# A change to a kernel

A Trainium2 kernel in raw Bass. Each change is traced through the code before it is run; then its result is given, and at the end why.

## The inputs

From the reference program:

~~~python
kernel_name = 'mk_sandwich_d1_jaxref_r4_cadaa4'
_drawn_inputs = setup_inputs
def setup_inputs(seed: int=0):
    np.random.seed(seed)
    _w = jnp.asarray
    def _L0_attn_setup():
        import math
        import jax, jax.numpy as jnp
        import numpy as np
        D_MODEL = 512
        NUM_HEADS = 16
        D_HEAD = D_MODEL // NUM_HEADS
        THETA = 10000.0
        def _rope_tables(seq_len, d_head):
            idx = jnp.arange(0, d_head, 2, dtype=jnp.float32)
            inv_freq = THETA ** (-idx / d_head)
            angles = jnp.arange(seq_len, dtype=jnp.float32)[:, None] * inv_freq[None, :]
            return (jnp.cos(angles), jnp.sin(angles))
        def _apply_rope(x, cos, sin):
            B, H, S, d = x.shape
            xp = x.reshape(B, H, S, d // 2, 2)
            xe, xo = (xp[..., 0], xp[..., 1])
            rot = jnp.stack([xe * cos - xo * sin, xe * sin + xo * cos], axis=-1)
            return rot.reshape(B, H, S, d)
        key = jax.random.key(seed)
        k_x, k_q, k_k, k_v, k_o = jax.random.split(key, 5)
        std = math.sqrt(2.0 / (D_MODEL + D_MODEL))
        x = jax.random.normal(k_x, (4, 512, D_MODEL), dtype=jnp.float32)
        Wq = jax.random.normal(k_q, (D_MODEL, D_MODEL), dtype=jnp.float32) * std
        Wk = jax.random.normal(k_k, (D_MODEL, D_MODEL), dtype=jnp.float32) * std
        Wv = jax.random.normal(k_v, (D_MODEL, D_MODEL), dtype=jnp.float32) * std
        Wo = jax.random.normal(k_o, (D_MODEL, D_MODEL), dtype=jnp.float32) * std
        return {'x': x, 'Wq': Wq, 'Wk': Wk, 'Wv': Wv, 'Wo': Wo}
    _L0_attn_in = _L0_attn_setup()
    def _L0_ffn_setup():
        import jax, jax.numpy as jnp
        import numpy as np
        E = 64
        K = 8
        D = 512
        F = 128
        FS = 128
        key = jax.random.key(seed)
        ks = jax.random.split(key, 9)
        s = 0.02
        return {'x': jax.random.normal(ks[0], (2, 256, D), jnp.float32), 'router_w': jax.random.normal(ks[1], (E, D), jnp.float32) * s, 'Wg': jax.random.normal(ks[2], (E, F, D), jnp.float32) * s, 'Wu': jax.random.normal(ks[3], (E, F, D), jnp.float32) * s, 'Wd': jax.random.normal(ks[4], (E, D, F), jnp.float32) * s, 'Wsg': jax.random.normal(ks[5], (FS, D), jnp.float32) * s, 'Wsu': jax.random.normal(ks[6], (FS, D), jnp.float32) * s, 'Wsd': jax.random.normal(ks[7], (D, FS), jnp.float32) * s, 'Wse': jax.random.normal(ks[8], (1, D), jnp.float32) * s}
    _L0_ffn_in = _L0_ffn_setup()
    _d = {'L0_attn_x': _L0_attn_in['x'], 'L0_attn_Wq': _L0_attn_in['Wq'], 'L0_attn_Wk': _L0_attn_in['Wk'], 'L0_attn_Wv': _L0_attn_in['Wv'], 'L0_attn_Wo': _L0_attn_in['Wo'], 'L0_ffn_router_w': _L0_ffn_in['router_w'], 'L0_ffn_Wg': _L0_ffn_in['Wg'], 'L0_ffn_Wu': _L0_ffn_in['Wu'], 'L0_ffn_Wd': _L0_ffn_in['Wd'], 'L0_ffn_Wsg': _L0_ffn_in['Wsg'], 'L0_ffn_Wsu': _L0_ffn_in['Wsu'], 'L0_ffn_Wsd': _L0_ffn_in['Wsd'], 'L0_ffn_Wse': _L0_ffn_in['Wse']}
    _x0 = _d['L0_attn_x']
    _d['L0_attn_x'] = jax.random.normal(jax.random.fold_in(jax.random.key(seed), 1), (4, 512, 512), dtype=_x0.dtype)
    del _x0
    return _d
def setup_inputs(seed=0):
    import zlib
    import numpy as np
    out = dict(_drawn_inputs(seed))
    spreads = {}
    factors = {}
    for name, (base, spread) in spreads.items():
        noise = np.random.default_rng([zlib.crc32(name.encode()), seed]).standard_normal(out[name].shape)
        drawn = base * np.exp(spread * noise) if base else spread * noise
        out[name] = jnp.asarray(drawn.astype(out[name].dtype))
    for name, factor in factors.items():
        out[name] = (out[name] * factor).astype(out[name].dtype)
    return out
~~~

## The kernel

This version passes the check below. Parts that the changes do not touch are left out, as marked.

~~~python
from contextlib import ExitStack
import numpy as np
import concourse.bass as bass
from concourse import mybir
FP32 = mybir.dt.float32
FP16 = mybir.dt.float16
INT32 = mybir.dt.int32
ACT = mybir.ActivationFunctionType
ALU = mybir.AluOpType
AX = mybir.AxisListType
P = 128
B, S, D = 4, 512, 512
H, DH = 16, 32
E, K, F = 64, 8, 128
THETA = 10000.0
EPS = 1e-5
TB = S // P
TILES = B * TB
DC = D // P
HG = P // DH
G = H // HG
QKV = 3 * P
GATEUP = 2 * F
MASKED = -1.0e38
SCALE = float(DH) ** -0.5
WCOLS = DC * GATEUP + D
NW = 8
XROW = D + E
HIGH = (B * S * K + E * (P - 1)) // P + 1
RING = 16
STEPPED = tuple(m for m in range(B * S // P * K) if m % 2 == 1)
DEEP = 6
TABLES = 3
COLS = HIGH + 2 * DEEP
LATE = 3
EARLY = TILES - LATE
HEAD = DEEP + 2
FILL_A = {3: 0, 4: 1, 5: 3, 6: 4, 7: 6, 8: 8, 9: 9, 10: 11, 11: 12, 12: 14}
FILL_B = {4: 2, 6: 5, 7: 7, 9: 10, 11: 13, 12: 15}
BLOCKS = G * TB
ATT = B * BLOCKS
LEAD_PROJ = 4
LEAD_QKT = 2
ON_ACT = 3
FIRST_STEPS = [("xt", 0), ("xt", 1), ("proj", 0), ("xt", 2), ("proj", 1), ("xt", 3), ("proj", 2), ("qkt", 0),
               ("proj", 3), ("qkt", 1)]
NOWHERE = TABLES * B * S
SUM_ON_PE = tuple(i for i in range(TILES) if i not in (0, 3, 5, 8, 10, 13, 15))
NORM_X_AT = (BLOCKS - 6, BLOCKS - 5, BLOCKS - 3, BLOCKS - 2)
def sandwich_kernel(nc, x, wqkv, wo, router, experts, rope, mask, ident, before, ones, upto, below,
                    steps, count, token, out):
    ctx = ExitStack()
    with ctx:
        def sb(name, shape, dtype=FP32):
            return ctx.enter_context(nc.sbuf_tensor(name, shape, dtype))
        def sem(name):
            return ctx.enter_context(nc.semaphore(name))
# ... lines 58 to 118 left out
        earlier = qkv_all[:, 1024:2048 + E].rearrange("p (t e) -> p t e", e=E)
# ... lines 120 to 145 left out
        def table_of(q):
            return (q + 1) % TABLES
        def sums_of(i):
            return sums[i // TB][:, i % TB, :, :]
        neg_max = sb("neg_max", [P, 4])
        den = sb("den", [P, 4])
        x2_rows = nc.dram_tensor("x2_rows", (B * S, XROW), FP32).ap()
        all_sums = nc.dram_tensor("sum_rows", (TABLES * B * S, D), FP32).ap()
        sum_rows = [all_sums[p * B * S:(p + 1) * B * S, :] for p in range(TABLES)]
        all_sums_v = all_sums.rearrange("(s t p) d -> p t s d", s=TABLES, p=P)
        ps = ctx.enter_context(nc.psum_tensor("ps", [P, 8, 512], FP32))
# ... lines 157 to 164 left out
        NIN = 14
# ... lines 166 to 174 left out
        s_xn = sem("s_xn")
        s_xt_ps = sem("s_xt_ps")
        s_xt = sem("s_xt")
        s_qkv_ps = sem("s_qkv_ps")
        s_qkv = sem("s_qkv")
# ... lines 180 to 261 left out
        s_out = sem("s_out")
        s_x2d = [sem(f"s_x2d{p}") for p in range(2)]
        s_combd = sem("s_combd")
        s_ysh = sem("s_ysh")
        s_wl = [sem(f"s_wl{r}") for r in range(NW)]
        s_ws = sem("s_ws")
        s_gather = [sem(f"s_gather{q}") for q in range(DEEP)]
        s_scatter = [sem(f"s_scatter{p}") for p in range(TABLES)]
        s_sums = [sem(f"s_sums{i}") for i in range(TILES)]
        def sum_bank(i):
            return ps[:, 4 + SUM_ON_PE.index(i) % 4, :]
        block = ctx.enter_context(nc.Block())
        x_v = x.rearrange("(t p) d -> p t d", p=P)
        out_v = out.rearrange("(t p) d -> p t d", p=P)
        sums_v = [r.rearrange("(t p) d -> p t d", p=P) for r in sum_rows]
        x2_v = x2_rows.rearrange("(t p) d -> p t d", p=P)
        LOADS = [(ident_sb[:, :], ident), (rope_sb[:, :, :], rope),
                 (mask_sb[:, :], mask), (wo_sb[:, :, :], wo), (router_sb[:, :, :], router),
                 (before_sb[:, :], before), (ones_sb[:, :], ones), (upto_sb[:, :], upto), (below_sb[:, :], below),
                 (steps_sb[:, :], steps), (count_sb[:, :], count), (token_sb[:, :], token)]
        I_IDENT, I_ROPE, I_MASK, I_WO, I_ROUTER, I_BEFORE, I_ONES, I_UPTO, I_BELOW, I_STEPS, I_COUNT, I_TOKEN, I_WQKV,\
            I_WQKV0 = range(NIN)
        def every_batch(eng, body):
            with eng.Fori(0, B - 1) as b:
                body(b, False)
            body(B - 1, True)
        @block.sync
        def _(sp):
            sp.dma_start(x_sb[:, 0, :], x_v[:, 0, :]).then_inc(s_x0[0], 16)
            sp.dma_start(ident_sb[:, :], ident).then_inc(s_in[I_IDENT], 16)
            sp.dma_start(x_sb[:, 1, :], x_v[:, 1, :]).then_inc(s_x0[1], 16)
            sp.dma_start(wqkv_sb[:, :, 0, :], wqkv[:, :, 0, :]).then_inc(s_in[I_WQKV0], 16)
            for t in range(2, TB):
                sp.dma_start(x_sb[:, t, :], x_v[:, t, :]).then_inc(s_x0[t], 16)
            sp.dma_start(*LOADS[I_ROPE]).then_inc(s_in[I_ROPE], 16)
            for b in range(1, B):
                sp.dma_start(x_sb[:, b * TB:(b + 1) * TB, :], x_v[:, b * TB:(b + 1) * TB, :]).then_inc(s_xin[b], 16)
            sp.dma_start(*LOADS[I_MASK]).then_inc(s_in[I_MASK], 16)
            sp.dma_start(wqkv_sb[:, :, 1, :], wqkv[:, :, 1, :]).then_inc(s_wqkv1, 16)
            sp.dma_start(wqkv_sb[:, :, 2:G, :], wqkv[:, :, 2:G, :]).then_inc(s_in[I_WQKV], 16)
            for i in range(I_WO, len(LOADS)):
                sp.dma_start(*LOADS[i]).then_inc(s_in[i], 16)
            sp.wait_ge(s_attn, ATT)
            for r in range(NW - 1):
                sp.dma_start(w_ring[:, r, :], experts[r]).then_inc(s_wl[r], 16)
            sp.dma_start(w_ring[:, NW - 1, :], experts[E]).then_inc(s_ws, 16)
            for i in range(TILES):
                sp.wait_ge(s_x2, i + 1)
                sp.dma_start(x2_v[:, i, 0:D], xn[:, i % 2, :]).then_inc(s_x2d[i % 2], 16)
            sp.wait_ge(s_comb, 1)
            with nc.allow_non_contiguous_dma(reason="64 weights beside each row"):
                sp.dma_start(x2_v[:, :, D:XROW], prob_e).then_inc(s_combd, 16)
            for r in range(NW - 1):
                sp.wait_ge(s_wl[r], 16)
                sp.sem_inc(s_ready, 1)
            def keep_shared(lo, hi):
                sp.wait_ge(s_sy, hi)
                sp.dma_start(sums_v[0][:, lo:hi, :], y_shared[:, lo:hi, :]).then_inc(s_ysh, 16)
            sp.wait_ge(s_scatter[0], 32)
            keep_shared(0, 6)
            keep_shared(6, EARLY)
            sp.wait_ge(s_sdn, TILES)
            sp.dma_start(w_ring[:, NW - 1, :], experts[NW - 1]).then_inc(s_wl[NW - 1], 16)
            keep_shared(EARLY, TILES)
            sp.wait_ge(s_wl[NW - 1], 16)
            sp.sem_inc(s_ready, 1)
            sp.wait_ge(s_tables, 4)
            with sp.Fori(0, E // NW - 1) as j:
                for r in range(NW):
                    end = sp.value_load(ends_i[0:1, bass.ts(j * NW + r, 1)], min_val=1, max_val=HIGH)
                    sp.wait_ge(s_dn, end)
                    sp.dma_start(w_ring[:, r, :], experts[j * NW + (r + NW)]).then_inc(s_wl[r], 16)
                    if r >= 2:
                        sp.wait_ge(s_wl[r - 2], (j + 2) * 16)
                        sp.sem_inc(s_ready, 1)
                for r in range(NW - 2, NW):
                    sp.wait_ge(s_wl[r], (j + 2) * 16)
                    sp.sem_inc(s_ready, 1)
            sp.wait_ge(s_routed, 1)
            for i in range(TILES):
                sp.dma_start(sums_of(i), all_sums_v[:, i, :, :]).then_inc(s_sums[i], 16)
            for i in range(TILES):
                sp.wait_ge(s_fin, i + 1)
                sp.dma_start(out_v[:, i, :], x_sb[:, i, :]).then_inc(s_out, 16)
            sp.wait_ge(s_out, 16 * TILES)
        @block.gpsimd
        def _(pool):
            def rope_tile(n, g, t):
                src = qkv[:, g % 2, t, 0:2 * P]
                pair = src.rearrange("p (h j e) -> p h j e", h=2 * HG, e=2)
                sin_pair = rope_sin[:, :].rearrange("p (h j e) -> p h j e", h=2 * HG, e=2)
                heads = src.rearrange("p (h d) -> p h d", h=2 * HG)
                cos = rope_sb[:, t, 0:DH].rearrange("p (o d) -> p o d", o=1).broadcast_to([P, 2 * HG, DH])
                nsin = rope_sb[:, t, DH:DH + 16].rearrange("p (o d) -> p o d", o=1).broadcast_to([P, 2 * HG, 16])
                psin = rope_sb[:, t, DH + 16:DH + 32].rearrange("p (o d) -> p o d", o=1).broadcast_to([P, 2 * HG, 16])
                pool.wait_ge(s_qkv, n + 1)
                pool.tensor_tensor(out=rope_cos[:, :].rearrange("p (h d) -> p h d", h=2 * HG), in0=heads,
                                   in1=cos, op=ALU.mult).then_inc(s_rtmp, 1)
                pool.tensor_tensor(out=sin_pair[:, :, :, 0], in0=pair[:, :, :, 1], in1=nsin,
                                   op=ALU.mult).then_inc(s_rtmp, 1)
                pool.tensor_tensor(out=sin_pair[:, :, :, 1], in0=pair[:, :, :, 0], in1=psin,
                                   op=ALU.mult).then_inc(s_rtmp, 1)
                if not isinstance(n, int) or n >= 2:
                    pool.wait_ge(s_qkt_ps, n - 1)
                pool.wait_ge(s_rtmp, (n + 1) * 3)
                pool.tensor_tensor(out=roped[:, t % 2, :], in0=rope_cos[:, :], in1=rope_sin[:, :],
                                   op=ALU.add).then_inc(s_rope, 1)
                pool.wait_ge(s_rope, n + 1)
            pool.memset(zeros, 0.0).then_inc(s_zero, 1)
            pool.wait_ge(s_in[I_ROPE], 16)
            rope_tile(0, 0, 0)
            rope_tile(1, 0, 1)
            rope_tile(2, 0, 2)
            rope_tile(3, 0, 3)
            pool.wait_ge(s_zero, 1)
            pool.wait_ge(s_in[I_WQKV], 16)
            for p in range(TABLES):
                for half in range(2):
                    pool.dma_start(sums_v[p][:, 8 * half:8 * half + 8, :],
                                   zeros.rearrange("p c n -> p (c n)").rearrange("p (t n) -> p t n", n=D)).then_inc(s_scatter[p], 16)
            def batch(b, last):
                for i in range(BLOCKS - (LEAD_PROJ if last else 0)):
                    rope_tile(b * BLOCKS + (i + LEAD_PROJ), (i // TB + 1) % G, i % TB)
            every_batch(pool, batch)
            for i in range(TILES + 4):
                if i < TILES:
                    pool.wait_ge(s_stat, i + 1)
                    pool.tensor_tensor(out=x_sb[:, i, :], in0=x_sb[:, i, :], in1=delta[:, i % 2, :],
                                       op=ALU.add).then_inc(s_x1, 1)
                if i == 0:
                    pool.memset(earlier[:, 0, :], 0.0).then_inc(s_first, 1)
                if i >= 4:
                    k = i - 4
                    pool.wait_ge(s_chosen, k + 1)
                    if k == 0:
                        pool.wait_ge(s_first, 1)
                    else:
                        pool.wait_ge(s_prefix, k)
                    pool.tensor_tensor(out=earlier[:, k + 1, :], in0=earlier[:, k, :], in1=chosen[:, k, :],
                                       op=ALU.add).then_inc(s_prefix, 1)
            for i in range(EARLY):
                pool.wait_ge(s_up, i + 1)
                if i >= 2:
                    pool.wait_ge(s_sht, i - 1)
                pool.tensor_tensor(out=hidden[:, i % 2, :], in0=gate[:, i % 2, :], in1=up_s[:, i % 2, :],
                                   op=ALU.mult).then_inc(s_shid, 1)
# ... lines 408 to 415 left out
            def gather(q, at):
                pool.indirect_dma_start(rows[q], None, x2_rows,
                                        bass.IndirectOffsetOnAxis(ap=at, axis=0)).then_inc(s_gather[q], 16)
            def scatter(q):
                p = table_of(q)
                pool.indirect_dma_start(all_sums, bass.IndirectOffsetOnAxis(ap=idx[:, q, 1:2], axis=0), y_sb[q],
                                        None, bounds_check=last_sum, oob_is_err=False,
                                        compute_op=ALU.add).then_inc(s_scatter[p], 16)
            last_sum = pool.to_reg(TABLES * B * S - 1)
# ... lines 425 to 437 left out
            def pass_tile(j, c, gathers):
# ... lines 439 to 448 left out
                scatter(c)
            with pool.Fori(0, full) as j:
                for c in range(DEEP):
                    pass_tile(j, c, True)
            for c in range(DEEP):
                pass_tile(full, c, c < 2)
# ... lines 455 to 470 left out
        def _(act):
            eps = small[:, 0, 3:4]
            act.wait_ge(s_eps, 1)
            for t in range(TB):
                act.wait_ge(s_ln, t + 1)
                act.activation(rstd[:, t:t + 1], moments[:, t, 1:2], ACT.Sqrt, bias=eps).then_inc(s_std, 1)
            def evac_xt(b4, t, bank):
                act.wait_ge(s_xt_ps, b4 + t + 1)
                act.activation(x_t[:, :, bass.ts(t, P)], bank.rearrange("p (c n) -> p c n", c=DC),
                               ACT.Copy).then_inc(s_xt, 1)
            def evac_qkv(n, g, t, bank):
                act.wait_ge(s_qkv_ps, n + 1)
                act.activation(qkv[:, g % 2, t, :], bank[:, 0:QKV], ACT.Copy).then_inc(s_qkv, 1)
            for kind, t in FIRST_STEPS:
                if kind == "xt":
                    evac_xt(0, t, first_xt_bank[t])
                if kind == "proj":
                    evac_qkv(t, 0, t, first_qkv_bank[t])
            for b in range(1, B):
                act.wait_ge(s_ln, TB + b)
                act.activation(rstd[:, b * TB:(b + 1) * TB], moments[:, b * TB:(b + 1) * TB, 1], ACT.Sqrt, bias=eps).then_inc(s_std, 1)
            def exp(k, qt, h):
                n = (qt + 1) * P
                act.wait_ge(s_masked, k * HG + (h + 1))
                if not (isinstance(k, int) and k == 0):
                    act.wait_ge(s_turned, k * HG - (HG - 1 - h))
                    if h == 0:
                        act.wait_ge(s_rden, k)
                act.activation(probs[:, h, 0:n], s_bank[h][:, 0:n], ACT.Exp, bias=neg_max[:, h:h + 1],
                               scale=-1.0, accum_out=den[:, h:h + 1]).then_inc(s_exp, 1)
            def evac_pt(k, i, h):
                qt = i % TB
                act.wait_ge(s_turned, k * HG + (h + 1))
                act.activation(probs_t[:, i % 2, h, 0:qt + 1, :],
                               pt_bank[h % 2].rearrange("p (k n) -> p k n", k=TB)[:, 0:qt + 1, :],
                               ACT.Copy).then_inc(s_pt, 1)
            def evac_rden(k):
                act.wait_ge(s_rden_ps, k + 1)
                if not (isinstance(k, int) and k == 0):
                    act.wait_ge(s_attn, k)
                act.activation(rden_t, rden_bank, ACT.Copy).then_inc(s_rden_t, 1)
            for h in range(HG):
                exp(0, 0, h)
            def batch(b, last):
                for i in range(BLOCKS):
                    k = b * BLOCKS + i
                    evac_pt(k, i, 0)
                    evac_pt(k, i, 1)
                    if i >= BLOCKS - TB and not last:
                        evac_xt((b + 1) * TB, i % TB, qkv_bank)
                    evac_pt(k, i, 2)
                    evac_rden(k)
                    if i + 1 < BLOCKS or not last:
                        for h in range(HG):
                            exp(b * BLOCKS + (i + 1), (i + 1) % TB, h)
                    if i < BLOCKS - TB or not last:
                        evac_qkv(b * BLOCKS + (i + LEAD_PROJ), (i // TB + 1) % G, i % TB, qkv_bank)
            every_batch(act, batch)
            for i in range(TILES + 3):
                if i < TILES:
                    act.wait_ge(s_var_y, i + 1)
                    act.activation(small[:, i % 4, 2:3], small[:, i % 4, 1:2], ACT.Sqrt, bias=eps).then_inc(s_std_y, 1)
                if 1 <= i <= TILES:
                    r = i - 1
                    act.wait_ge(s_var_x, r + 1)
                    act.activation(small[:, r % 4, 6:7], small[:, r % 4, 5:6], ACT.Sqrt, bias=eps).then_inc(s_std_x, 1)
                if i == 2:
                    for p in range(TABLES):
                        act.wait_ge(s_scatter[p], 32)
                if 2 <= i < TILES + 2:
                    k = i - 2
                    act.wait_ge(s_x2t_ps, k + 1)
                    act.activation(x2_t[:, :, bass.ts(k, P)], ps[:, 2 + k % 2, :].rearrange("p (c n) -> p c n", c=DC),
                                   ACT.Copy).then_inc(s_x2t, 1)
                if i >= 3:
                    k = i - 3
                    act.wait_ge(s_log_ps, k + 1)
                    act.activation(logits[:, k, :], ps[:, 4 + k % 2, 0:E + 1], ACT.Copy).then_inc(s_log, 1)
                if 1 <= i <= TILES:
                    r = i - 1
# ... lines 551 to 562 left out
            def steps_of(n):
                for m in range(n * K, (n + 1) * K):
                    if m in STEPPED:
                        if m >= RING:
                            act.wait_ge(s_one_used, m - RING + 1)
                        act.activation(high_1[:, m % RING, :], count_sb[:, :], ACT.Sign,
                                       bias=step_at[:, n, m % K:m % K + 1]).then_inc(s_step, 1)
            def shared_gate(i):
                act.wait_ge(s_sgu, i + 1)
                if i < EARLY:
                    bank = ps[:, 6 if i == 0 else 2 + i % 2, 0:GATEUP]
                    if i >= 2:
                        act.wait_ge(s_shid, i - 1)
                    act.activation(gate[:, i % 2, :], bank[:, 0:F], ACT.Silu).then_inc(s_silu, 1)
                    act.activation(up_s[:, i % 2, :], bank[:, F:GATEUP], ACT.Copy).then_inc(s_up, 1)
                else:
                    bank = ps[:, 7 if i == TILES - 1 else 2 + i % 2, 0:GATEUP]
                    act.activation(late_gate[:, i - EARLY, :], bank[:, 0:F], ACT.Silu).then_inc(s_silu, 1)
            def shared_hidden(k):
                act.wait_ge(s_sht, k + 1)
                if k < EARLY:
                    if k >= 2:
                        act.wait_ge(s_sdn, k - 1)
                    act.activation(hidden_t[:, k % 2, :], ps[:, 4, 0:P], ACT.Copy).then_inc(s_shte, 1)
                else:
                    act.activation(late_turned[:, k - EARLY, :], ps[:, 4, 0:P], ACT.Copy).then_inc(s_shte, 1)
            def shared_y(k):
                act.wait_ge(s_sdn, k + 1)
                if k == 0:
                    act.wait_ge(s_sigmoid, 1)
                act.activation(y_shared[:, k, :], ps[:, 7 if k == TILES - 1 else 5, :], ACT.Copy, scale=rt[:, 4, k:k + 1]).then_inc(s_sy, 1)
# ... lines 594 to 607 left out
            def turned(t, p):
                need = act.value_load(weights_i[0:1, bass.ts(t, 1)], min_val=1, max_val=E)
                act.wait_ge(s_ready, need)
                act.wait_ge(s_xg_ps, t + 1)
                act.activation(rows_t[:, p, :, :], ps[:, p, :].rearrange("p (c n) -> p c n", c=DC),
                               ACT.Copy).then_inc(s_xg, 1)
            def silu(t, p):
                act.wait_ge(s_gu, t + 1)
                act.activation(gate[:, p, :], ps[:, 2 + p, 0:F], ACT.Silu).then_inc(s_gate, 1)
# ... lines 617 to 630 left out
            turned(2, 0)
            shared_y(15)
            with act.Fori(0, quads) as j:
                for c in range(DEEP):
                    t = j * DEEP + (c + 1)
                    turned(t + 2, (c + 1) % 2)
                    silu(t + 1, c % 2)
            act.preload_act_table(ACT.Sqrt)
            for i in range(TILES + 1):
                if i < TILES:
                    act.wait_ge(s_lnb, i + 1)
                    act.activation(rstd[:, i:i + 1], moments[:, i, 1:2], ACT.Sqrt, bias=small[:, 0, 3:4]).then_inc(s_lnf, 1)
                if i >= 1:
                    k = i - 1
                    act.wait_ge(s_lnd, k + 1)
                    total = sum_bank(k) if k in SUM_ON_PE else sums_of(k)[:, 0, :]
                    act.activation(sums_of(k)[:, 0, :], total, ACT.Identity, bias=moments[:, k, 0:1],
                                   scale=rstd[:, k:k + 1]).then_inc(s_norm, 1)
        @block.tensor
        def _(pe):
            def xt(b4, t, bank):
                pe.wait_ge(s_xn, b4 + t + 1)
                if not isinstance(b4, int):
                    pe.wait_ge(s_qkv, b4 * G + t)
                for c in range(DC):
                    mm = pe.transpose(bank[:, bass.ts(c, P)], xn[:, t % 2, bass.ts(c, P)], ident_sb[:, :])
                mm.then_inc(s_xt_ps, 1)
            def proj(n, g, t, bank, after_xt=None):
                if after_xt is not None:
                    pe.wait_ge(s_xt, after_xt + t + 1)
                else:
                    pe.wait_ge(s_qkv, n)
                for c in range(DC):
                    mm = pe.matmul(bank[:, 0:QKV], x_t[:, c, bass.ts(t, P)], wqkv_sb[:, c, g % G, :],
                                   start=(c == 0), stop=(c == DC - 1))
                mm.then_inc(s_qkv_ps, 1)
            def qkt(n, t, k):
                pe.wait_ge(s_rope, n + 1)
                if isinstance(n, int) and n < LEAD_QKT:
                    pe.wait_ge(s_qkv, TB - 1)
                if not (isinstance(n, int) and n == 0):
                    pe.wait_ge(s_qkt, n)
                if k is not None and not (isinstance(k, int) and k == 0):
                    pe.wait_ge(s_attn, k)
                for c in range(2):
                    mm = pe.transpose(turn_bank[:, bass.ts(c, P)], roped[:, t % 2, bass.ts(c, P)], ident_sb[:, :])
                mm.then_inc(s_qkt_ps, 1)
            def score(k, i):
                g, qt = divmod(i, TB)
                n = (qt + 1) * P
                if isinstance(k, int) and k == 0:
                    pe.wait_ge(s_qkt, 1)
                    pe.wait_ge(s_xt, TB)
                else:
                    pe.wait_ge(s_qkt, k + 1)
                    pe.wait_ge(s_exp, k * HG)
                for h in range(HG):
                    rows_h = slice(DH * h, DH * (h + 1))
                    mm = pe.matmul(s_bank[h][:, 0:n], qk_t[rows_h, g % 2, 0, bass.ts(qt, P)], qk_t[rows_h, g % 2, 1, 0:n],
                                   start=True, stop=True)
                mm.then_inc(s_scored, 1)
            pe.wait_ge(s_in[I_IDENT], 16)
            for kind, t in FIRST_STEPS:
                if kind == "xt":
                    xt(0, t, first_xt_bank[t])
                if kind == "proj":
                    if t == 0:
                        pe.wait_ge(s_in[I_WQKV0], 16)
                    proj(t, 0, t, first_qkv_bank[t], after_xt=0)
                if kind == "qkt":
                    qkt(t, t, None)
            score(0, 0)
            pe.wait_ge(s_wqkv1, 16)
            def turn(k, i, h):
                qt = i % TB
                pe.wait_ge(s_exp, k * HG + (h + 1))
                if h >= 2:
                    pe.wait_ge(s_pt, k * ON_ACT + (h - 1))
                elif isinstance(k, int) and k == 0:
                    pe.wait_ge(s_qkv, 2)
                elif h == 0:
                    pe.wait_ge(s_pt, k * ON_ACT)
                else:
                    pe.wait_ge(s_pt_dve, k)
                for c in range(qt + 1):
                    mm = pe.transpose(pt_bank[h % 2][:, bass.ts(c, P)], probs[:, h, bass.ts(c, P)], ident_sb[:, :])
                mm.then_inc(s_turned, 1)
            def turn_rden(k, qkts):
                pe.wait_ge(s_rden, k + 1)
                pe.wait_ge(s_qkt, qkts)
                if not (isinstance(k, int) and k == 0):
                    pe.wait_ge(s_attn, k)
                pe.transpose(rden_bank, rden[:, :, :].rearrange("p h d -> p (h d)"), ident_sb[:, :]).then_inc(s_rden_ps, 1)
            def weigh(k, i):
                g, qt = divmod(i, TB)
                pe.wait_ge(s_pt, (k + 1) * ON_ACT)
                pe.wait_ge(s_pt_dve, k + 1)
                pe.wait_ge(s_rden_t, k + 1)
                for c in range(qt + 1):
                    for h in range(HG):
                        v0 = 2 * P + DH * h
                        mm = pe.matmul(av_bank[DH * h:DH * (h + 1), :], qkv[:, g % 2, c, v0:v0 + DH],
                                       probs_t[:, i % 2, h, c, :], start=(c == 0), stop=(c == qt))
                mm.then_inc(s_av, 1)
            def batch(b, last):
                for i in range(BLOCKS):
                    k = b * BLOCKS + i
                    turn(k, i, 0)
                    turn(k, i, 1)
                    if i + LEAD_QKT < BLOCKS or not last:
                        qkt(b * BLOCKS + (i + LEAD_QKT), (i + LEAD_QKT) % TB, k)
                    if i + 1 < BLOCKS or not last:
                        score(b * BLOCKS + (i + 1), (i + 1) % BLOCKS)
                    if i >= BLOCKS - TB and not last:
                        xt((b + 1) * TB, i % TB, qkv_bank)
                    if i == TB:
                        pe.wait_ge(s_in[I_WQKV], 16)
                    turn(k, i, 2)
                    turn(k, i, 3)
                    turn_rden(k, b * BLOCKS + min(i + LEAD_QKT + 1, BLOCKS) if last else b * BLOCKS + (i + LEAD_QKT + 1))
                    if i < BLOCKS - TB or not last:
                        proj(b * BLOCKS + (i + LEAD_PROJ), (i // TB + 1) % G, i % TB, qkv_bank,
                             after_xt=(b + 1) * TB if i >= BLOCKS - TB else None)
                    weigh(k, i)
            every_batch(pe, batch)
            pe.wait_ge(s_attn, ATT)
            pe.wait_ge(s_in[I_WO], 16)
            pe.wait_ge(s_in[I_ROUTER], 16)
            def project(i):
                if i >= 2:
                    pe.wait_ge(s_stat, i - 1)
                for g in range(G):
                    mm = pe.matmul(ps[:, i % 2, :], attn_t[:, i, g, :], wo_sb[:, g, :], start=(g == 0), stop=(g == G - 1))
                mm.then_inc(s_y_ps, 1)
            def turn_x2(i):
                pe.wait_ge(s_x2, i + 1)
                if i >= 2:
                    pe.wait_ge(s_x2t, i - 1)
                for c in range(DC):
                    mm = pe.transpose(ps[:, 2 + i % 2, bass.ts(c, P)], xn[:, i % 2, bass.ts(c, P)], ident_sb[:, :])
                mm.then_inc(s_x2t_ps, 1)
            def route(i):
                pe.wait_ge(s_x2t, i + 1)
                if i >= 2:
                    pe.wait_ge(s_log, i - 1)
                for c in range(DC):
                    mm = pe.matmul(ps[:, 4 + i % 2, 0:E + 1], x2_t[:, c, bass.ts(i, P)], router_sb[:, c, :],
                                   start=(c == 0), stop=(c == DC - 1))
                mm.then_inc(s_log_ps, 1)
# ... lines 780 to 793 left out
            def shared_turn(i):
                if i < EARLY:
                    pe.wait_ge(s_shid, i + 1)
                else:
                    pe.wait_ge(s_late, i - EARLY + 1)
                if i >= 1:
                    pe.wait_ge(s_shte, i)
                if i == 0:
                    pe.wait_ge(s_log, TILES)
                h = hidden[:, i % 2, :] if i < EARLY else late_hidden[:, i - EARLY, :]
                pe.transpose(ps[:, 4, 0:P], h, ident_sb[:, :]).then_inc(s_sht, 1)
            def shared_down(i):
                pe.wait_ge(s_shte, i + 1)
                if 1 <= i < TILES - 1:
                    pe.wait_ge(s_sy, i)
                h = hidden_t[:, i % 2, :] if i < EARLY else late_turned[:, i - EARLY, :]
                pe.matmul(ps[:, 7 if i == TILES - 1 else 5, :], h, w_ring[:, NW - 1, DC * GATEUP:WCOLS],
                          start=True, stop=True).then_inc(s_sdn, 1)
            tables = ps[:, 7, :]
            def spread_rows(half):
                o = ps[:, half, :]
                pe.wait_ge(s_in[I_BEFORE], 16)
                pe.wait_ge(s_in[I_ONES], 16)
                pe.wait_ge(s_stat, TILES)
                pe.wait_ge(s_prefix, 8 * half + 8)
                mine = chosen[:, 8 * half:8 * half + 8, :].rearrange("p t e -> p (t e)")
                ahead = earlier[:, 8 * half:8 * half + 8, :].rearrange("p t e -> p (t e)")
                pe.matmul(o, before_sb[:, :], mine, start=True, stop=False)
                pe.matmul(o, ones_sb[:, :], ahead, start=False, stop=False)
            def count_rows():
                pe.wait_ge(s_prefix, TILES)
                pe.matmul(tables[0:E, 0:1], earlier[:, TILES, :], ones_sb[:, 0:1], start=True, stop=True).then_inc(s_cnt_ps, 1)
            def place_rows():
                for i in (I_UPTO, I_BELOW):
                    pe.wait_ge(s_in[i], 16)
                pe.wait_ge(s_cnt, 1)
                pe.matmul(tables[0:E, 8:9], upto_sb[:, :], n_col[:, 1:2], start=True, stop=True)
                pe.matmul(tables[0:1, 16:16 + E], n_col[:, 1:2], upto_sb[:, :], start=True, stop=True).then_inc(s_ends_ps, 1)
                for half in range(2):
                    below_8 = below_sb[:, :].rearrange("f (o e) -> f o e", o=1).broadcast_to([E, 8, E])
                    pe.matmul(ps[:, half, :], n_rep, below_8, start=False, stop=True).then_inc(s_slots_ps, 1)
            def tile_rows():
                pe.wait_ge(s_cnt, 2)
                pe.wait_ge(s_step_at, 1)
                pe.matmul(ps[0:1, 0, 0:HIGH], ones_sb[0:E, 0:1], past_end, start=True, stop=True).then_inc(s_row_ps, 1)
            def fill_table(n):
                for m in range(n * K, (n + 1) * K):
# ... lines 841 to 865 left out
            def load_slots(j):
                pe.load(slots_at, ring_i[0:1, bass.ts(j, 1), :].rearrange("o j k -> o (j k)"))
            def slot_of(k):
                return pe.snap(slots_at[k], min_val=0, max_val=NW - 1)
# ... lines 870 to 885 left out
            def turn_rows(t, q, r):
                p = q % 2
                pe.wait_ge(s_gather[q], r)
                if not isinstance(t, int) or t >= 2:
                    pe.wait_ge(s_xg, t - 1)
                for c in range(DC):
                    mm = pe.transpose(ps[:, p, bass.ts(c, P)], rows[q][:, bass.ts(c, P)], ident_sb[:, :])
                mm.then_inc(s_xg_ps, 1)
            def up(t, p, slot):
                pe.wait_ge(s_xg, t + 1)
                for c in range(DC):
                    mm = pe.matmul(ps[:, 2 + p, 0:GATEUP], rows_t[:, p, c, :], w_ring[:, slot, c * GATEUP:(c + 1) * GATEUP],
                                   start=(c == 0), stop=(c == DC - 1))
                mm.then_inc(s_gu, 1)
            def turn_hidden(t, p):
                pe.wait_ge(s_hid, t + 1)
                pe.transpose(ps[:, 4, 0:P], hidden[:, p, :], ident_sb[:, :]).then_inc(s_ht_ps, 1)
            def down(t, p, slot):
                pe.wait_ge(s_ht, t + 1)
                pe.matmul(ps[:, 5 + p, :], hidden_t[:, p, :], w_ring[:, slot, DC * GATEUP:WCOLS],
                          start=True, stop=True).then_inc(s_dn, 1)
            pe.sem_inc(s_dn, 1)
            shared_up(13)
# ... lines 909 to 928 left out
            shared_down(15)
            with pe.Fori(0, quads) as j:
                for c in range(DEEP):
                    t = j * DEEP + (c + 1)
                    turn_rows(t + 2, (c + 3) % DEEP, (j + (1 + (c + 3) // DEEP)) * 16)
                    turn_hidden(t, (c + 1) % 2)
                    up(t + 1, c % 2, slot_of(c + 2))
                    down(t, (c + 1) % 2, slot_of(c + 1))
                load_slots(j + 1)
            for n, i in enumerate(SUM_ON_PE):
                pe.wait_ge(s_sums[i], 16)
                if n >= 4:
                    pe.wait_ge(s_norm, SUM_ON_PE[n - 4] + 1)
                for p in range(TABLES):
                    mm = pe.matmul(sum_bank(i), ident_sb[:, :], sums_of(i)[:, p, :], start=(p == 0), stop=(p == TABLES - 1))
                mm.then_inc(s_sum_ps, 1)
        @block.vector
        def _(dve):
            dve.memset(small[:, 0, 3:4], EPS).then_inc(s_eps, 1)
            def moments_of_tile(m):
                dve.bn_stats(stats[:, m, :], x_sb[:, m, :]).then_inc(s_moments, 1)
            def norm_x(b4, t):
                m = b4 + t
                if not isinstance(b4, int) or t >= 2:
                    dve.wait_ge(s_xt_ps, m - 1)
                dve.tensor_scalar(xn[:, t % 2, :], x_sb[:, m, :], moments[:, m, 0:1], rstd[:, bass.ts(m, 1)],
                                  ALU.subtract, ALU.mult).then_inc(s_xn, 1)
            def take_qkt(n, g, t):
                dve.wait_ge(s_qkt_ps, n + 1)
                dve.tensor_copy(qk_t[:, g % 2, :, bass.ts(t, P)],
                                turn_bank.rearrange("p (o n) -> p o n", o=2)).then_inc(s_qkt, 1)
            def scale_tile(t):
                dve.wait_ge(s_std, t + 1)
                dve.reciprocal(rstd[:, t:t + 1], rstd[:, t:t + 1]).then_inc(s_rstd, 1)
                dve.wait_ge(s_rstd, t + 1)
                norm_x(0, t)
            for t in range(TB):
                dve.wait_ge(s_x0[t], 16)
                moments_of_tile(t)
                dve.wait_ge(s_moments, t + 1)
                dve.bn_aggr(moments[:, t, :], stats[:, t, :]).then_inc(s_ln, 1)
                if t >= 1:
                    dve.wait_ge(s_ln, t)
                    scale_tile(t - 1)
            dve.wait_ge(s_ln, TB)
            scale_tile(TB - 1)
            for b in range(1, B):
# ... lines 976 to 979 left out
                    moments_of_tile(m)
                for m in range(b * TB, (b + 1) * TB):
                    dve.wait_ge(s_moments, m + 1)
                    ins = dve.bn_aggr(moments[:, m, :], stats[:, m, :])
                ins.then_inc(s_ln, 1)
            for t in range(1, LEAD_QKT):
                take_qkt(t, 0, t)
            dve.wait_ge(s_std, TB + B - 1)
            dve.reciprocal(rstd[:, TB:TILES], rstd[:, TB:TILES]).then_inc(s_rstd, 1)
            dve.wait_ge(s_rstd, TB + 1)
            dve.wait_ge(s_ln, TB + B - 1)
            dve.wait_ge(s_in[I_MASK], 16)
            def masked(k, qt, h):
                if h == 0:
                    dve.wait_ge(s_scored, k + 1)
                    dve.sem_inc(s_seen, 1)
                n = (qt + 1) * P
                sc = s_bank[h][:, 0:n]
                dve.tensor_tensor_reduce(sc, sc, mask_sb[:, S - n:S], -SCALE, 3.0e38, ALU.add, ALU.min,
                                         neg_max[:, h:h + 1]).then_inc(s_masked, 1)
            def invert(k):
                dve.wait_ge(s_exp, (k + 1) * HG)
                if not (isinstance(k, int) and k == 0):
                    dve.wait_ge(s_rden_ps, k)
                dve.reciprocal(rden[:, :, :], den[:, :].rearrange("p (h o) -> p h o", o=1).broadcast_to([P, HG, DH])
                               ).then_inc(s_rden, 1)
            def evac_pt(k, i):
                qt, h = i % TB, HG - 1
                dve.wait_ge(s_turned, (k + 1) * HG)
                dve.tensor_copy(probs_t[:, i % 2, h, 0:qt + 1, :],
                                pt_bank[h % 2].rearrange("p (k n) -> p k n", k=TB)[:, 0:qt + 1, :]).then_inc(s_pt_dve, 1)
            def weighted(b, k, i):
                g, qt = divmod(i, TB)
                dve.wait_ge(s_av, k + 1)
                dve.tensor_tensor(out=attn_t[:, b * TB + qt, g, :], in0=av_bank, in1=rden_t,
                                  op=ALU.mult).then_inc(s_attn, 1)
            for h in range(HG):
                masked(0, 0, h)
            invert(0)
            def batch(b, last):
                for i in range(BLOCKS):
                    k = b * BLOCKS + i
                    more = i + 1 < BLOCKS or not last
                    k1, q1 = b * BLOCKS + (i + 1), (i + 1) % TB
                    if i + LEAD_QKT < BLOCKS or not last:
                        j = i + LEAD_QKT
                        take_qkt(b * BLOCKS + j, j // TB % G, j % TB)
                    if more:
                        masked(k1, q1, 0)
                        masked(k1, q1, 1)
                    evac_pt(k, i)
                    if more:
                        masked(k1, q1, 2)
                        masked(k1, q1, 3)
                    weighted(b, k, i)
                    if more:
                        invert(k1)
                    if i in NORM_X_AT and not last:
                        norm_x((b + 1) * TB, NORM_X_AT.index(i))
            every_batch(dve, batch)
            dve.wait_ge(s_in[I_COUNT], 16)
            dve.tensor_copy(count_h[:, :], count_sb[:, 0:HIGH]).then_inc(s_own, 1)
            own = [1]
            def step(ins):
                own[0] += 1
                ins.then_inc(s_own, 1)
                dve.wait_ge(s_own, own[0])
            def mark(ins):
                own[0] += 1
                ins.then_inc(s_own, 1)
                return own[0]
            for i in range(TILES + 4):
                y_in, x_in, l_in = i < TILES, 1 <= i <= TILES, i >= 4
                r, k = i - 1, i - 4
                small_y, small_x = small[:, i % 4, :], small[:, r % 4, :]
                if y_in:
                    dve.wait_ge(s_y_ps, i + 1)
                    y_stats = mark(dve.bn_stats(stats[:, i, :], ps[:, i % 2, :]))
                if l_in:
                    dve.wait_ge(s_log, k + 1)
                    tops = mark(dve.max(top[:, k, :], logits[:, k, 0:E]))
                if y_in:
# ... lines 1062 to 1089 left out
            def highest(n):
                return top[:, :, 0:1].broadcast_to([P, TILES, n])
# ... lines 1092 to 1170 left out
            def tokens(lo, hi):
                step(dve.tensor_copy(stepped_f[:, lo:hi + 1], ps[:, 7, lo:hi + 1]))
                step(dve.tensor_tensor(out=step_d[:, lo:hi], in0=stepped_f[:, lo + 1:hi + 1], in1=stepped_f[:, lo:hi],
                                       op=ALU.subtract))
                step(dve.scalar_tensor_tensor(out=table_f[:, lo:hi], in0=step_d[:, lo:hi], scalar=0.5, in1=ps[:, 6, lo:hi],
                                              op0=ALU.mult, op1=ALU.add))
                step(dve.tensor_scalar(table_z[:, lo:hi], table_f[:, lo:hi], 0.0, float(NOWHERE + 1), ALU.is_equal, ALU.mult))
                return dve.scalar_tensor_tensor(out=token_i[:, lo:hi], in0=table_f[:, lo:hi], scalar=-1.0,
                                                in1=table_z[:, lo:hi], op0=ALU.add, op1=ALU.add)
# ... lines 1180 to 1186 left out
            def shared_late(i):
                dve.wait_ge(s_silu, i + 1)
                bank = ps[:, 7 if i == TILES - 1 else 2 + i % 2, 0:GATEUP]
                dve.tensor_tensor(out=late_hidden[:, i - EARLY, :], in0=late_gate[:, i - EARLY, :], in1=bank[:, F:GATEUP],
                                  op=ALU.mult).then_inc(s_late, 1)
            def stage_gather(t, q):
                dve.tensor_scalar(idx[:, q, 0:1], token_i[:, bass.ts(t, 1)], B * S - 1, None, ALU.min).then_inc(s_idx, 1)
            def expert_of(t):
                return dve.value_load(col_i[0:1, bass.ts(t, 1)], min_val=0, max_val=E - 1)
            def weight(t, q, r):
                col = expert_of(t)
                dve.wait_ge(s_gather[q], r)
                dve.tensor_scalar(wcol[:, q % 2:q % 2 + 1], rows[q][:, D:XROW][:, bass.ts(col, 1)], 1.0, None,
                                  ALU.mult).then_inc(s_weight, 1)
            def hide(t, p):
                dve.wait_ge(s_gate, t + 1)
                dve.wait_ge(s_weight, t + 1)
                dve.scalar_tensor_tensor(out=hidden[:, p, :], in0=gate[:, p, :], scalar=wcol[:, p:p + 1],
                                         in1=ps[:, 2 + p, F:GATEUP], op0=ALU.mult, op1=ALU.mult).then_inc(s_hid, 1)
            def take_y(t, q, r):
                dve.wait_ge(s_dn, t + 2)
                dve.wait_ge(s_scatter[table_of(q)], r)
                if q == 2:
                    dve.wait_ge(s_ysh, 48)
                dve.tensor_scalar(idx[:, q, 1:2], token_i[:, bass.ts(t, 1)], table_of(q) * B * S, None, ALU.add)
                dve.tensor_scalar(y_sb[q], ps[:, 5 + q % 2, :], 1.0, None, ALU.mult).then_inc(s_y, 1)
            def take_hidden(t, p):
                dve.wait_ge(s_ht_ps, t + 1)
                dve.tensor_scalar(hidden_t[:, p, :], ps[:, 4, 0:P], 1.0, None, ALU.mult).then_inc(s_ht, 1)
# ... lines 1216 to 1226 left out
            for p in range(TABLES):
                dve.wait_ge(s_scatter[p], 32)
            with dve.Fori(0, quads) as j:
                for c in range(DEEP):
                    t = j * DEEP + (c + 1)
# ... lines 1232 to 1238 left out
            def total_of(i):
                if i in SUM_ON_PE:
                    dve.wait_ge(s_sum_ps, SUM_ON_PE.index(i) + 1)
                    return sum_bank(i)
                y = sums_of(i)[:, 0, :]
                dve.wait_ge(s_sums[i], 16)
                step(dve.tensor_tensor(out=y, in0=y, in1=sums_of(i)[:, 1, :], op=ALU.add))
                step(dve.tensor_tensor(out=y, in0=y, in1=sums_of(i)[:, 2, :], op=ALU.add))
                return y
# ... lines 1248 to 1284 left out
def kernel(L0_attn_x, L0_attn_Wq, L0_attn_Wk, L0_attn_Wv, L0_attn_Wo, L0_ffn_router_w, L0_ffn_Wg, L0_ffn_Wu,
           L0_ffn_Wd, L0_ffn_Wsg, L0_ffn_Wsu, L0_ffn_Wsd, L0_ffn_Wse):
    import concourse.bacc as bacc
    from concourse.bass_utils import run_bass_kernel_spmd
    def chunks(w):
        w = np.asarray(w)
        return w.T.reshape(-1, P, w.shape[0]).transpose(1, 0, 2)
# ... lines 1292 to 1305 left out
    arrays = {n: np.ascontiguousarray(a) for n, a in arrays.items()}
    nc = bacc.Bacc("TRN2", target_bir_lowering=False, num_devices=1)
    args = [nc.dram_tensor(n, a.shape, mybir.dt.from_np(a.dtype), kind="ExternalInput").ap() for n, a in arrays.items()]
    out = nc.dram_tensor("out", (B * S, D), FP32, kind="ExternalOutput").ap()
# ... lines 1310 to 1313 left out
~~~

## The check

Each version is built for the chip and then run in the instruction-level simulator with its race detector on. The run must end, and the outputs must be finite and agree with the reference within bounds. A version can fail by a data race, a semaphore race, a deadlock, NaN or inf, wrong values, a read of memory that it has not written, or a refusal by the build. The simulator fills memory that was never written with NaN and refuses most reads of bytes that still belong to an earlier tile. The race detector takes semaphore waits and drains, with what follows from them, as order. Queue order serves between TensorE's matmuls and transposes, except in the row-tile case below; on another engine it does not order a compute instruction's write after an earlier compute instruction's read, whatever the distance. It also counts as data races, when nothing orders them, two engines on one PSUM bank and 32-partition quadrant, reads included; two matmuls from different row tiles of one tiling mode into one bank and quadrant; and two Pool instructions in which different Q7 cores both read or both write the same 16 partitions, the cores being counted from each operand's start partition. A wait on an engine's compute instruction covers its earlier compute instructions. Most reads of SBUF or PSUM bytes last written under another tensor's name are refused, padding included.

## Change 1, to the kernel above

~~~diff
--- before.py
+++ after.py
@@ -281,10 +281,9 @@
                  (steps_sb[:, :], steps), (count_sb[:, :], count), (token_sb[:, :], token)]
         I_IDENT, I_ROPE, I_MASK, I_WO, I_ROUTER, I_BEFORE, I_ONES, I_UPTO, I_BELOW, I_STEPS, I_COUNT, I_TOKEN, I_WQKV,\
             I_WQKV0 = range(NIN)
-        def every_batch(eng, body):
-            with eng.Fori(0, B - 1) as b:
-                body(b, False)
-            body(B - 1, True)
+        def every_batch(body):
+            for b in range(B):
+                body(b, b == B - 1)
         @block.sync
         def _(sp):
             sp.dma_start(x_sb[:, 0, :], x_v[:, 0, :]).then_inc(s_x0[0], 16)
@@ -382,7 +381,7 @@
             def batch(b, last):
                 for i in range(BLOCKS - (LEAD_PROJ if last else 0)):
                     rope_tile(b * BLOCKS + (i + LEAD_PROJ), (i // TB + 1) % G, i % TB)
-            every_batch(pool, batch)
+            every_batch(batch)
             for i in range(TILES + 4):
                 if i < TILES:
                     pool.wait_ge(s_stat, i + 1)
@@ -525,7 +524,7 @@
                             exp(b * BLOCKS + (i + 1), (i + 1) % TB, h)
                     if i < BLOCKS - TB or not last:
                         evac_qkv(b * BLOCKS + (i + LEAD_PROJ), (i // TB + 1) % G, i % TB, qkv_bank)
-            every_batch(act, batch)
+            every_batch(batch)
             for i in range(TILES + 3):
                 if i < TILES:
                     act.wait_ge(s_var_y, i + 1)
@@ -752,7 +751,7 @@
                         proj(b * BLOCKS + (i + LEAD_PROJ), (i // TB + 1) % G, i % TB, qkv_bank,
                              after_xt=(b + 1) * TB if i >= BLOCKS - TB else None)
                     weigh(k, i)
-            every_batch(pe, batch)
+            every_batch(batch)
             pe.wait_ge(s_attn, ATT)
             pe.wait_ge(s_in[I_WO], 16)
             pe.wait_ge(s_in[I_ROUTER], 16)
@@ -1036,7 +1035,7 @@
                         invert(k1)
                     if i in NORM_X_AT and not last:
                         norm_x((b + 1) * TB, NORM_X_AT.index(i))
-            every_batch(dve, batch)
+            every_batch(batch)
             dve.wait_ge(s_in[I_COUNT], 16)
             dve.tensor_copy(count_h[:, :], count_sb[:, 0:HIGH]).then_inc(s_own, 1)
             own = [1]
~~~

### Trace

1. The hunks, in order.
 - `every_batch` loses its `eng` argument and its `Fori`. A Python `for b in range(B)` now calls `body(b, b == B - 1)` with b = 0, 1, 2, 3. No buffer is named here, but the type of every index built from `b` changes for batches 0 to 2.
 - gpsimd call: `rope_tile` with n = b*16+i+4. It touches `qkv`, `rope_cos`, `rope_sin`, `roped`, `s_qkv`, `s_rtmp`, `s_qkt_ps` and `s_rope`.
 - scalar call: `evac_pt`, `evac_xt`, `evac_rden`, `exp`, `evac_qkv`. It touches `qkv_bank`, `pt_bank`, `s_bank`, `rden_bank` and `s_pt`, `s_xt`, `s_qkv`, `s_exp`, `s_rden_t`.
 - tensor call: `turn`, `qkt`, `score`, `xt`, `turn_rden`, `proj`, `weigh`, with their banks and semaphores.
 - vector call: `take_qkt`, `masked`, `evac_pt`, `weighted`, `invert`, `norm_x`.

2. Trip counts. The old loop ran the symbolic b over 0, 1, 2 and then int 3. The new one runs int 0, 1, 2, 3, with `last` true only at 3. The number of blocks and each `(b, i)` body are equal, so increments are unchanged: 64 on `s_attn`, matching `ATT` = 4*16. What can differ is every `isinstance(..., int)` test, for b = 0 to 2.

3. Pool. `if not isinstance(n, int) or n >= 2` with n from 4 (b=0, i=0) to 63 (b=3, i=11): always true through n >= 2, so the `s_qkt_ps` wait stays. This engine's stream keeps its waits.

4. Scalar. `exp` is called with k from 1 up, so the k == 0 exception is not taken. `evac_rden(0)` now skips `act.wait_ge(s_attn, 0)`, a wait that any value meets. `evac_xt` and `evac_qkv` contain no type test. Nothing real is lost.

5. Tensor `turn(0, 0, h)` for h = 0 and 1. Formerly k was symbolic, so it waited `s_pt >= 0` and `s_pt_dve >= 0`. Now it takes `elif isinstance(k, int) and k == 0: pe.wait_ge(s_qkv, 2)`. Can that hang? The scalar stream evacuates proj 0 to 3 in `FIRST_STEPS`, before `exp(0, 0, h)`, and `turn` already waited for `s_exp`, so `s_qkv` is at least 4. It closes with a stronger but already met wait. For h = 2 and 3 the first branch is used as before.

6. Tensor `qkt`. In batch 0, n starts at 2, so `n < LEAD_QKT` is false and `pe.wait_ge(s_qkt, n)` remains. With k = 0 only a wait for `s_attn >= 0` goes. `score` has k >= 1 in the batch body, so the `s_qkt` and `s_exp` waits remain. `turn_rden(0, ...)` loses only a wait for 0.

7. Vector `norm_x((b + 1) * TB, t)`: `if not isinstance(b4, int) or t >= 2`. For t = 0 and 1 the wait `s_xt_ps >= m - 1` is now gone. Does the write of `xn[:, t % 2, :]` overtake an earlier transpose? Batch 0, i = 10: m = 4 writes `xn[:, 0, :]`, last read by `xt(0, 2)` in `FIRST_STEPS`. Before this, the vector stream ran `weighted`, whose `dve.wait_ge(s_av, k + 1)` asks for 11. The tensor instruction that raises it lies after that transpose, and a wait covers earlier instructions of that engine. Tile 5 at i = 11 overwrites `xn[:, 1, :]`, last read by `xt(0, 3)`, covered by `s_av >= 12`. For batch 1, tile 8 at k = 26 replaces tile 6, which was transposed at k = 14, covered by `s_av >= 27`. Batch 2 is alike. These two dropped waits are harmless. `invert(k1)` has k1 >= 1 and keeps its wait.

8. Tensor `xt`: `if not isinstance(b4, int): pe.wait_ge(s_qkv, b4 * G + t)`. The batch call is `xt((b + 1) * TB, i % TB, qkv_bank)`. It was symbolic in all three non-last batches. Now b4 = 4, 8, 12 are ints, so this wait vanishes from all twelve calls. What did it protect? Take b = 0, i = 12, t = 0: it asked `s_qkv >= 16`. The previous block, i = 11, ran `proj(15, ..., qkv_bank)`, and the scalar engine reads that bank in `evac_qkv(15, ...)`, whose increment makes 16. So the wait held the transpose back until exactly that read ended. Then `pe.transpose(bank[...])` overwrites columns 0 to 511 of the same `qkv_bank`, while the read takes columns 0 to 383.

9. Does something else order `evac_qkv(15)` before this transpose? The scalar order in iteration 11 is `evac_rden(11)`, `exp(12, h)` for four heads, then `evac_qkv(15)`. The tensor waits in block 12 before `xt`:
 - `turn(12, 12, 0)`: `s_exp >= 49` and `s_pt >= 36`. Both are met before `evac_qkv(15)`.
 - `turn(12, 12, 1)`: `s_exp >= 50`, `s_pt_dve >= 12`; the latter is block 11's vector copy.
 - `qkt(14, ...)`: `s_rope >= 15`. `rope_tile(14)` waits `s_qkv >= 15`, one short of 16. `s_qkt >= 14` and `s_attn >= 12` belong to earlier work.
 - `score(13, 13)`: `s_qkt >= 14` and `s_exp >= 52`. Head 3 of `exp(12)` is the 52nd, the scalar instruction directly in front of `evac_qkv(15)`.
 - `xt` itself: `s_xn >= 5`, raised by `norm_x` at vector block 10.
 None reaches the 16th `s_qkv`.

10. Could a later tile be better covered? At i = 14, t = 2, the needed count is 18. `norm_x` for tile 6 runs after `invert(14)`, which waits `s_exp >= 60`. That again stops just before `evac_qkv(17)`. The rope chain gives `s_rope >= 17`, hence `s_qkv >= 17`, still one short. At i = 15 the needed count is 19 and the chain gives 18. The same offset holds in batches 1 and 2: for b = 1, i = 12, 32 is needed and 31 is implied.

11. Can the queue itself help? Scalar and tensor engines are separate streams. The Trainium skill's PSUM page says accesses by two engines to one bank and quadrant need a semaphore between them, reads included. Here both touch all 128 partitions of one bank. The later `proj(16)` waits `s_xt >= 5`, which comes after the transpose and does not order it backwards.

12. Other effects. Integer indices in `bass.ts(m, 1)` and `attn_t[:, b * TB + qt, g, :]` were already used in batch 3. No wait threshold became unreachable, so no cycle appears. Lines defining the banks are left out, but both sides name `qkv_bank`, so the overlap does not depend on them.

13. Weighing. The lost `s_qkv` wait in `xt` leaves a scalar read and a tensor write of `qkv_bank` unordered, first at batch 0, block 12. On timing, the transpose may also destroy projections before they are evacuated, but the missing order exists on every schedule and is met first. The forecast is a data race on that PSUM bank.

Verdict before the run: it fails with a data race (chance of passing: 3 in 100).

### Result

The version failed with a data race.

~~~text
PsumBankConflict: PSUM bank conflict (core 0): PE WRITE(ps) and the earlier Activation READ(ps) both use PSUM bank 7, partitions 0-31, and nothing orders them: the earlier instruction is Activation instruction #127 and engine PE is only synchronized with Activation instructions through #126.
Prior Instruction I-1626 : ACT Activation wait:S[s_qkv_ps]>=16 out=[dt.float32@qkv_all_set+2688:[[3072, 128], [1, 384]]] in=[dt.float32@ps_set+3584:[[4096, 128], [1, 384]], 0, 1, 0] func=ActivationFunctionType.Copy  update:S[s_qkv]++1
Current Instruction I-4263 :  PE Matmult wait:S[s_xn]>=5 out=[dt.float32@ps_set+3584:[[4096, 128], [1, 128]]] in=[dt.float32@ident_sb_set:[[128, 128], [1, 128]], dt.float32@work_set+4096:[[5120, 128], [1, 128]]] start_tensor_calc=True stop_tensor_calc=True is_transpose=True tile_size=(128, 128) tile_position=(0, 0) 
~~~

## Trying a fix

Steps 8 and 9 found this fault: I-1626 is `evac_qkv(15)`, Activation instruction #127, reading PSUM bank 7; I-4263 is the first transpose of `xt(4, 0, qkv_bank)`. Integer `b4` skips the `s_qkv >= 16` wait, leaving PE synchronized only through #126.

~~~diff
--- before.py
+++ after.py
@@ -650,5 +650,5 @@
             def xt(b4, t, bank):
                 pe.wait_ge(s_xn, b4 + t + 1)
-                if not isinstance(b4, int):
+                if b4 > 0:
                     pe.wait_ge(s_qkv, b4 * G + t)
                 for c in range(DC):
~~~

With `b4` at 4, 8 and 12 the test restores all twelve waits, from `s_qkv >= 16` to 51; `xt(0, ...)` still skips them. Each count comes from `evac_qkv` of the preceding block, whose projection is already issued, so no cycle forms. The `norm_x` waits dropped for t = 0 and 1 stay covered by `s_av`. The remaining risk is a second fault hidden behind the first, which looks small. Chance of passing: 92 in 100.

The patched version passed the check.

The run confirms that the twelve restored `s_qkv` waits close the race without a deadlock, and the check finds no second fault behind it; the patched version was not run on a chip. The patch cures the fault. It gives up no overlap that the kernel before the change had, and the unrolled Python loop stays. The waits that `norm_x` lost for t = 0 and 1 stay out, and the check passes without them.

## Why change 1 failed

The deciding rule is the check's: two engines on one PSUM bank and quadrant need a semaphore order, reads included. The Trainium skill's PSUM page agrees. Before the change a symbolic `b4` kept the wait in `xt`. A chip is exposed too: overlap raises an error and corrupts reads, and even without a same-cycle collision the transpose could overwrite projections before they are copied. How often that happens was not run.

The trace in hindsight. The forecast was right, and steps 8 and 9 decided it. One aside in step 12 is false: batch 3 never calls `norm_x`, because of `not last`, so the integer `bass.ts(m, 1)` was already used in `norm_x(0, t)` from `scale_tile`, not in batch 3. The conclusion that integer indices are legal there does not change. The bank's definition is left out; step 12 relied on both sides naming `qkv_bank`, and the message confirms bank 7. Step 7 judged the waits that `norm_x` lost to be harmless, through `s_av`. The patched version still runs without them and passes, which supports that judgement.

To carry over. When a symbolic loop becomes a Python loop, evaluate each `isinstance(..., int)` guard for the new int values, and for every wait that disappears compare its threshold with what the remaining waits imply, down to the last increment.
